# A change to a kernel

A Trainium2 kernel in raw Bass. Each change is traced through the code before it is run; then its result is given, and at the end why.

## The inputs

From the reference program:

~~~python
kernel_name = 'mk_gnn_preln_d2_gnn_r8_c8a63d'
~~~

The reference program's inputs, by name, type and shape:

~~~text
x: float32 [12500, 128]
src: int32 [400000]
dst: int32 [400000]
edge_type_8: int32 [400000]
edge_weight: float32 [400000]
L0_gnn_W1: float32 [257, 128]
L0_gnn_b1: float32 [128]
L0_gnn_W2: float32 [128, 128]
L0_gnn_b2: float32 [128]
L0_gnn_U1: float32 [256, 128]
L0_gnn_c1: float32 [128]
L0_gnn_U2: float32 [128, 128]
L0_gnn_c2: float32 [128]
L1_gnn_weight: float32 [4, 128, 128]
L1_gnn_w_comp: float32 [8, 4]
L1_gnn_root_weight: float32 [128, 128]
L1_gnn_bias: float32 [128]
~~~

## The kernel

This version passes the check below. Parts that the changes do not touch are left out, as marked.

~~~python
import concourse.bass as bass
from concourse import mybir
from contextlib import ExitStack
P = 128
GT = 4
GE = GT * P
GPI = 8
TPI = GT * GPI
# ... lines 9 to 15 stand in the diff
GPL = 16
LEAD = 4
PPL = GPL // 2
QUAD = 2
BANKS = 4
OCT = 4
BEHIND = 11
def after(eng, sem, n):
    if not (isinstance(n, int) and n <= 0):
        eng.wait_ge(sem, n)
def there(k):
    return not (isinstance(k, int) and k < 0)
def gnn(nc, x, dst, first, last, src_cols, dst_cols, next_cols, type_cols, w, W1, b1, W2, b2, U1, c1, U2, c2,
        basis, comp_t, root, bias, out, n_real):
    fp32, bf16, i32 = mybir.dt.float32, mybir.dt.bfloat16, mybir.dt.int32
    ALU, ACT, AX = mybir.AluOpType, mybir.ActivationFunctionType, mybir.AxisListType
    NP, D = x.shape
    NT = NP // P
    ET = src_cols.shape[1]
    EP = ET * P
    ITERS = ET // TPI
    NGRP = ITERS * GPI
    NPAIR = NGRP // 2
    NB, _, _ = basis.shape
    NR = comp_t.shape[1]
    CH = 7
    NCH = NT // CH
    CW = CH * P
    CA = 4 * P
    MP = 112
    MG = NGRP // MP
    HALF = 2 * GE
    EPS = 1e-5
    LOW = 3.0e38
    FAR = 2.0 ** 20
    assert NT % (2 * CH) == 0 and 7 * MG * GE // 2 <= NP and NGRP % MP == 0 and D == P and ITERS >= 3 and NCH >= 8
    p_tab = nc.dram_tensor("p_tab", (NP, D), fp32).ap()
    q_tab = nc.dram_tensor("q_tab", (NP + W, D), fp32).ap()
    h2_tab = nc.dram_tensor("h2_tab", (NP, D), fp32).ap()
    marks = nc.dram_tensor("marks", (2, EP), bf16).ap()
    relc_tab = nc.dram_tensor("relc_tab", (P, ET), bf16).ap()
    p_rows = p_tab.rearrange("(t p) d -> p t d", p=P)
    q_rows = q_tab[0:NP, :].rearrange("(t p) d -> p t d", p=P)
    h2_rows = h2_tab.rearrange("(t p) d -> p t d", p=P)
    x_rows = x.rearrange("(t p) d -> p t d", p=P)
    out_rows = out.rearrange("(t p) d -> p t d", p=P)
    ctx = ExitStack()
    def sem(name):
        return ctx.enter_context(nc.semaphore(name))
    def tensors(stack, tag=""):
        def sb(name, shape, dt):
            return stack.enter_context(nc.sbuf_tensor(name + tag, shape, dt))
        def ps(name, shape):
            return stack.enter_context(nc.psum_tensor(name + tag, shape, fp32))
        return sb, ps
    def row(v):
        return v.rearrange("(a n) -> a n", a=1)
    def col(v):
        return v.rearrange("(n a) -> n a", a=1)
    def flat(v):
        return v.rearrange("p a d -> p (a d)")
    def pairs(eng, step, lead=1):
        for i in range(lead):
            for u in range(2):
                step(i, u)
        with eng.Fori(lead, NCH // 2 - 1) as i:
            for u in range(2):
                step(i, u)
        for u in range(2):
            step(NCH // 2 - 1, u)
    def sweep(eng, step):
        for s in range(TURN):
            step(0, s)
        with eng.Fori(1, NGRP // TURN - 1) as i:
            for s in range(TURN):
                step(i, s)
        for s in range(TURN):
            step(NGRP // TURN - 1, s)
    def marks_memory(work):
        n = MG * GE
# ... lines 96 to 104 left out
    def marks_sync_store(sp, m, wide=False):
# ... lines 106 to 141 left out
    def marks_vector_places(dve, m, base_b, relc):
# ... lines 143 to 149 left out
        nc.vector.scalar_tensor_tensor(out=g3(relc), in0=g3(dcol), scalar=shift[:, 0:1],
                                       in1=base_b[:, :].unsqueeze(2).to_broadcast([P, NGRP, GT]),
# ... lines 152 to 159 left out
    with ctx:
# ... lines 161 to 163 left out
        idx0 = keep("idx0", [P, ET], i32)
        win = keep("win", [1, NGRP], i32)
# ... lines 166 to 187 left out
        with ExitStack() as ph:
# ... lines 189 to 220 left out
            with nc.Block() as block:
                @block.sync
                def _(sp):
# ... lines 224 to 230 left out
                    for k in range(NCH):
                        if k + FIRST < NCH:
                            load(k + FIRST)
                        if k + FIRST == NCH:
                            sp.dma_start(idx0[:, :], src_cols).then_inc(idx_loaded, 16)
# ... lines 236 to 258 left out
                        nc.scalar.activation(std[:, k % 2, :], mv[:, k % 2, :, 1], ACT.Sqrt, bias=epsc[:, 0:1], scale=1.0).then_inc(std_done, 1)
                    def norm(k):
                        act.wait_ge(scaled, k + 1)
                        if k >= 2:
                            act.wait_ge(h_transposed, k - 1)
                        for t in range(CH):
                            ins = nc.scalar.activation(hn[:, k % 2, t, :], xa[:, k * CH + t, :], ACT.Relu,
                                                       bias=nmr[:, k % 2, t:t + 1], scale=rstd[:, k % 2, t:t + 1])
                        ins.then_inc(normed, 1)
                    def keep(k):
                        act.wait_ge(h_transposed, k + 1)
                        nc.scalar.activation(hT[:, k * CW:(k + 1) * CW], psH[:, k % 2, 0:CW], ACT.Copy).then_inc(h_kept, 1)
                    deviation(0)
                    for k in range(NCH):
                        if k + 1 < NCH:
                            deviation(k + 1)
                        norm(k)
                        if k >= 1:
                            keep(k - 1)
                    keep(NCH - 1)
                @block.tensor
                def _(pe):
                    pe.wait_ge(ident_ready, 1)
                    pe.wait_ge(w1_loaded, 16)
                    def turn(k):
                        pe.wait_ge(normed, k + 1)
                        if k >= 2:
                            pe.wait_ge(h_kept, k - 1)
                        for t in range(CH):
                            ins = nc.tensor.transpose(psH[:, k % 2, t * P:(t + 1) * P], hn[:, k % 2, t, :], ident[:, :])
                        ins.then_inc(h_transposed, 1)
                    def project(k):
                        pe.wait_ge(h_kept, k + 1)
                        if k >= 2:
                            pe.wait_ge(p_copied, k - 1)
                        for t in range(CH):
                            a = k * CW + t * P
                            ins = nc.tensor.matmul(psP[:, k % 2, t * P:(t + 1) * P], hT[:, a:a + P], w1a[:, :], start=True, stop=True)
                        ins.then_inc(p_done, 1)
                    for k in range(NCH):
                        turn(k)
                        if k >= 1:
                            project(k - 1)
                    project(NCH - 1)
                @block.vector
                def _(dve):
                    nc.vector.memset(epsc[:, :], EPS).then_inc(eps_ready, 1)
                    def moments(k):
                        dve.wait_ge(x_loaded[k], 16)
                        for t in range(CH):
                            ins = nc.vector.bn_stats(stat[:, k % 2, t, :], xa[:, k * CH + t, :])
                        ins.then_inc(stats_done, 1)
                        dve.wait_ge(stats_done, k + 1)
                        for t in range(CH):
                            ins = nc.vector.bn_aggr(mv[:, k % 2, t, :], stat[:, k % 2, t, :])
                        ins.then_inc(moments_done, 1)
                    def scale(k):
                        dve.wait_ge(std_done, k + 1)
                        if k >= 2:
                            dve.wait_ge(normed, k - 1)
                        nc.vector.reciprocal(rstd[:, k % 2, :], std[:, k % 2, :]).then_inc(rstd_done, 1)
                        dve.wait_ge(rstd_done, k + 1)
                        dve.wait_ge(moments_done, k + 1)
                        nc.vector.scalar_tensor_tensor(out=nmr[:, k % 2, :], in0=mv[:, k % 2, :, 0], scalar=-1.0, in1=rstd[:, k % 2, :],
                                                       op0=ALU.mult, op1=ALU.mult).then_inc(scaled, 1)
                    def copy(k):
                        dve.wait_ge(p_done, k + 1)
                        if k >= 2:
                            dve.wait_ge(p_stored[k % 2], 16 * (k // 2))
                        nc.vector.tensor_copy(pr[:, k % 2, :], psP[:, k % 2, 0:CW]).then_inc(p_copied, 1)
                    moments(0)
                    moments(1)
                    for k in range(NCH):
                        scale(k)
                        if k >= 2:
                            copy(k - 2)
                        if k + 2 < NCH:
                            moments(k + 2)
                    copy(NCH - 2)
                    copy(NCH - 1)
# ... lines 339 to 345 stand in the diff
        rows_loaded = [sem(f"rows_loaded{n}") for n in range(GPI // 2)]
        onehot_ready = sem("onehot_ready")
        z_done = sem("z_done")
        relu_done = sem("relu_done")
        msg_done = sem("msg_done")
        scanned = sem("scanned")
        back_done = sem("back_done")
        picks_ready = sem("picks_ready")
        picked = sem("picked")
        added = sem("added")
        tail_loaded = sem("tail_loaded")
        place_ready = sem("place_ready")
        w1b_loaded = sem("w1b_loaded")
        pad_zeroed = sem("pad_zeroed")
        pad_stored = sem("pad_stored")
        lasts_loaded = sem("lasts_loaded")
        q_done = sem("q_done")
# ... lines 363 to 369 stand in the diff
            with nc.Block() as block:
                @block.gpsimd
                def _(pool):
                    pool.dma_reset()
                    for s in sems:
                        pool.sem_clear(s)
        def max_edges(tag, again, wide=False):
            WQ = W + wide
            with ExitStack() as ph:
                sb, ps = tensors(ph, tag)
                G = sb("G", [P, GPI, GT, D], fp32)
                Qw = sb("Qw", [WQ + 1, GPI, D], fp32)
                oh = sb("oh", [WQ + 1, GPI, GE], fp32)
                Z = sb("Z", [P, 2, GE], fp32)
                R = sb("R", [P, 2, GE], fp32)
                O = sb("O", [P, 2, GE], fp32)
                E = sb("E", [P, 2, GT, W], fp32)
                pl = sb("pl", [WQ, GPI // 2, HALF], bf16)
                mk = sb("mk", [P, GPI // 2, HALF], bf16)
                idxs = sb("idxs", [P, TURN, GT], i32)
                assert NGRP % TURN == 0
                w2 = sb("w2", [P, D], fp32)
                b1c = sb("b1c", [P, 1], fp32)
                b2b = sb("b2b", [P, D], fp32)
                place = sb("place", [P, 1], fp32)
                if wide:
                    tail = sb("tail", [1, NGRP], i32)
                psZ = ps("psZ", [P, 2, GE])
                psM = ps("psM", [P, 2, GE])
                psB = ps("psB", [P, 2, GE])
                psE = ps("psE", [P, 2, GE])
                opening = not again and not wide
                if opening:
                    w1b = sb("w1b", [P, D], fp32)
                    zrow = sb("zrow", [W, D], fp32)
                    relc = sb("relc", [P, ET], bf16)
                    base_b = sb("base_b", [P, NGRP], i32)
                    ends = sb("ends", [1, NGRP], i32)
                    m = marks_memory(work[:, :])
                    qrow = [flat(Z[:, :, :])[:, 0:CW], flat(O[:, :, :])[:, 0:CW]]
                    psQ = [flat(psM[:, :, :]), flat(psB[:, :, :])]
# ... lines 411 to 416 stand in the diff
                            sp.dma_start(ends[:, :], row(last)).then_inc(lasts_loaded, 16)
                            marks_sync_store(sp, m)
                            marks_sync_cols(sp, m)
                            sp.wait_ge(pad_zeroed, 1)
                            sp.dma_start(q_tab[NP:NP + W, :], zrow[:, :]).then_inc(pad_stored, 16)
                        for s in range(GPI):
                            sp.dma_start(Qw[WQ:WQ + 1, s, :], W1[2 * D:2 * D + 1, :]).then_inc(w1c_loaded, 16)
                        sp.dma_start(w2[:, :], W2).then_inc(consts_loaded, 16)
                        sp.dma_start(b1c[:, :], col(b1)).then_inc(consts_loaded, 16)
                        sp.dma_start(b2b[:, :], b2.partition_broadcast(P)).then_inc(consts_loaded, 16)
                        if wide:
                            sp.dma_start(tail[:, :], row(last)).then_inc(tail_loaded, 16)
                            sp.wait_ge(tail_loaded, 16)
                        if opening:
                            for u in range(2):
                                sp.wait_ge(q_stored[u], 16 * (NCH // 2))
                            sp.wait_ge(pad_stored, 16)
                            sp.wait_ge(marks_stored, 32)
                        def step(i, s):
                            k, r = TURN * i + s, s % GPI
# ... lines 437 to 442 stand in the diff
                                r1 = sp.value_load(tail[0:1, bass.ds(k, 1)], min_val=0, max_val=NP)
                                sp.dma_start(Qw[W:WQ, r, :], q_tab[bass.ds(r1, 1), :]).then_inc(rows_loaded[r // 2], 16)
                            if s % 2 == 0:
                                h = r // 2
                                sp.dma_start(oh[WQ:WQ + 1, r:r + 2, :].rearrange("p a e -> p (a e)"),
                                             row(w)[:, bass.ds(k * GE, HALF)]).then_inc(rows_loaded[h], 16)
                                if there(k - GPI):
                                    sp.wait_ge(scanned, k - GPI + 3)
                                    sp.nop(nofuse=True)
                                sp.dma_start(pl[:, h, :], marks[0, bass.ds(k * GE, HALF)].partition_broadcast(WQ)
                                             ).then_inc(places_loaded[h], 16)
                                sp.dma_start(mk[:, h, :], marks[1, bass.ds(k * GE, HALF)].partition_broadcast(P)
                                             ).then_inc(masks_loaded[h], 16)
                        sweep(sp, step)
                        if opening:
                            marks_sync_end(sp, relc[:, :])
                    @block.gpsimd
                    def _(pool):
                        if opening:
                            pool.memset(zrow[:, :], 0.0).then_inc(pad_zeroed, 1)
# ... lines 463 to 469 stand in the diff
                                pool.nop(nofuse=True)
                            for j in range(GT):
                                pool.indirect_dma_start(G[:, r, j, :], None, p_tab,
                                                        bass.IndirectOffsetOnAxis(ap=idxs[:, s, j:j + 1], axis=0)
                                                        ).then_inc(gathered[r], 16)
                        sweep(pool, step)
                    @block.tensor
                    def _(pe):
                        if opening:
                            pe.wait_ge(w1b_loaded, 16)
                            for k in range(NCH):
                                if k >= 2:
                                    pe.wait_ge(q_copied, k - 1)
                                for t in range(CH):
                                    a = k * CW + t * P
                                    ins = nc.tensor.matmul(psQ[k % 2][:, t * P:(t + 1) * P], hT[:, a:a + P], w1b[:, :],
                                                           start=True, stop=True)
                                ins.then_inc(q_done, 1)
                        pe.wait_ge(consts_loaded, 48)
                        pe.wait_ge(w1c_loaded, 16 * GPI)
                        def z(i, s):
                            k, b, r = TURN * i + s, s % 2, s % GPI
                            n = TURN // GPI * i + s // GPI
                            pe.wait_ge(gathered[r], 16 * GT * (n + 1))
                            for j in range(GT):
                                nc.tensor.matmul(psZ[:, b, j * P:(j + 1) * P], G[:, r, j, :], ident[:, :], is_transpose=True,
                                                 start=j == 0, stop=False)
                            pe.wait_ge(onehot_ready, k + 1)
                            if s % 2 == 0:
                                pe.wait_ge(rows_loaded[r // 2], 16 * (3 + 2 * wide) * (n + 1))
                            nc.tensor.matmul(psZ[:, b, :], Qw[:, r, :], oh[:, r, :], start=False, stop=True).then_inc(z_done, 1)
                        def msg(k, b):
                            pe.wait_ge(relu_done, k + 1)
                            nc.tensor.matmul(psM[:, b, :], w2[:, :], Z[:, b, :], start=True, stop=True).then_inc(msg_done, 1)
                        def back(k, b):
                            pe.wait_ge(scanned, k + 2)
                            for j in range(GT):
                                ins = nc.tensor.transpose(psB[:, b, j * P:(j + 1) * P], R[:, b, j * P:(j + 1) * P], ident[:, :])
                            ins.then_inc(back_done, 1)
                        def pick(k, b):
                            pe.wait_ge(picks_ready, k + 1)
                            for j in range(GT):
                                ins = nc.tensor.matmul(psE[:, b, 0:W], O[:, b, j * P:(j + 1) * P], E[:, b, j, :],
                                                       start=j == 0, stop=j == GT - 1)
                            ins.then_inc(picked, 1)
                        def step(i, s):
                            k = TURN * i + s
                            z(i, s)
                            if there(k - 1):
                                msg(k - 1, (s + 1) % 2)
                            if there(k - 2):
                                back(k - 2, s % 2)
                            if there(k - 3):
                                pick(k - 3, (s + 1) % 2)
                        sweep(pe, step)
                        msg(NGRP - 1, 1)
                        back(NGRP - 2, 0)
                        pick(NGRP - 3, 1)
                        back(NGRP - 1, 1)
                        pick(NGRP - 2, 0)
                        pick(NGRP - 1, 1)
                    @block.scalar
                    def _(act):
                        if opening:
                            for k in range(NCH):
                                act.wait_ge(q_done, k + 1)
                                if k >= 2:
                                    act.wait_ge(q_stored[k % 2], 16 * (k // 2))
                                nc.scalar.activation(qrow[k % 2], psQ[k % 2][:, 0:CW], ACT.Copy).then_inc(q_copied, 1)
                                act.wait_ge(q_copied, k + 1)
                                act.dma_start(q_rows[:, k * CH:(k + 1) * CH, :],
                                              qrow[k % 2].rearrange("p (t d) -> p t d", t=CH)).then_inc(q_stored[k % 2], 16)
                            for u in range(2):
                                act.wait_ge(q_stored[u], 16 * (NCH // 2))
                        act.wait_ge(consts_loaded, 48)
                        def step(i, s):
                            k, b = TURN * i + s, s % 2
                            act.wait_ge(z_done, k + 1)
                            if there(k - 2):
                                act.wait_ge(msg_done, k - 1)
                            nc.scalar.activation(Z[:, b, :], psZ[:, b, :], ACT.Relu, bias=b1c[:, 0:1]).then_inc(relu_done, 1)
                        sweep(act, step)
                    @block.vector
# ... lines 553 to 565 stand in the diff
                                dve.wait_ge(z_done, k - GPI + 1)
                            dve.wait_ge(places_loaded[r // 2], 16 * (TURN // GPI * i + s // GPI + 1))
                            nc.vector.tensor_scalar(oh[0:WQ, r, :], pl[:, r // 2, b * GE:(b + 1) * GE], place[0:WQ, 0:1], None,
                                                    ALU.is_equal).then_inc(onehot_ready, 1)
                        def scan(i, s):
                            k, b, r = TURN * i + s, s % 2, s % GPI
                            dve.wait_ge(masks_loaded[r // 2], 16 * (TURN // GPI * i + s // GPI + 1))
                            dve.wait_ge(msg_done, k + 1)
                            dve.wait_ge(scanned, k + 1)
                            if there(k - 2):
                                dve.wait_ge(back_done, k - 1)
                            nc.vector.tensor_tensor_scan(R[:, b, :], mk[:, r // 2, b * GE:(b + 1) * GE], psM[:, b, :],
                                                         R[:, 1 - b, GE - 1:GE], ALU.add, ALU.max).then_inc(scanned, 1)
                        def picks(k, b):
                            dve.wait_ge(back_done, k + 1)
                            if there(k - 2):
                                dve.wait_ge(picked, k - 1)
                            nc.vector.tensor_tensor(O[:, b, :].rearrange("p (j d) -> p j d", j=GT),
                                                    psB[:, b, :].rearrange("p (j d) -> p j d", j=GT),
                                                    b2b[:, :].unsqueeze(1).to_broadcast([P, GT, D]), ALU.add)
                            nc.vector.tensor_tensor(E[:, b, :, :], lane[:, :].unsqueeze(1).to_broadcast([P, GT, W]),
                                                    relL[:, bass.ds(k * GT, GT)].unsqueeze(2).to_broadcast([P, GT, W]),
                                                    ALU.is_equal).then_inc(picks_ready, 1)
                        def add(k, b):
                            dve.wait_ge(picked, k + 1)
                            after(dve, added, k)
                            dve.nop(nofuse=True)
# ... lines 593 to 600 stand in the diff
                            marks_vector_lasts(dve, m, relc[:, :], relL)
                            dve.wait_ge(marks_stored, 32)
                            dve.wait_ge(lasts_loaded, 16)
                            nc.vector.tensor_tensor(ends[:, :], ends[:, :], win[:, :], ALU.subtract).then_inc(pass_step, 1)
                            dve.wait_ge(pass_step, 1)
                            nc.vector.tensor_reduce(npass[0:1, 0:1], ends[:, :], AX.X, ALU.max).then_inc(pass_step, 1)
                            dve.wait_ge(pass_step, 2)
                            nc.vector.tensor_scalar(npass[0:1, 0:1], npass[0:1, 0:1], LOGW, None, ALU.logical_shift_right).then_inc(pass_step, 1)
                            dve.wait_ge(pass_step, 3)
                            nc.vector.tensor_scalar(npass[0:1, 0:1], npass[0:1, 0:1], 1.0, None, ALU.add).then_inc(pass_step, 1)
                            dve.wait_ge(pass_step, 4)
                        if not again:
                            nc.vector.memset(aggT[:, 0:NP + W], 0.0).then_inc(agg_zeroed, 1)
                        dve.wait_ge(place_ready, 1)
                        for s in range(HOT):
                            onehot(0, s)
                        dve.wait_ge(consts_loaded, 48)
                        if not again:
                            dve.wait_ge(agg_zeroed, 1)
                        def step(i, s):
# ... lines 621 to 628 stand in the diff
                                picks(k - 2, s % 2)
                            if there(k - 3):
                                add(k - 3, (s + 1) % 2)
                        sweep(dve, step)
                        scan(NGRP // TURN - 1, TURN - 1)
                        picks(NGRP - 2, 0)
                        add(NGRP - 3, 1)
                        picks(NGRP - 1, 1)
                        add(NGRP - 2, 0)
                        add(NGRP - 1, 1)
        win_moved = sem("win_moved")
        def move_windows(tag, relL=None, wide=False):
            with ExitStack() as ph:
                sb, _ = tensors(ph, tag)
                if relL is None:
                    spare = hT
                    relL = sb("relLm", [P, ET], bf16)
                else:
                    spare = sb("spare", [P, 7 * MG * GE // 2], fp32)
                relc = sb("relcm", [P, ET], bf16)
                base_b = sb("basem", [P, NGRP], i32)
                m = marks_memory(spare[:, :])
                with nc.Block() as block:
                    @block.sync
                    def _(sp):
                        marks_sync(sp, m, base_b)
                        marks_sync_store(sp, m, wide)
                        marks_sync_cols(sp, m)
                        marks_sync_end(sp, relc[:, :])
                    @block.vector
                    def _(dve):
                        step = 0 if wide else W
                        nc.vector.tensor_scalar(win[0:1, :], win[0:1, :], float(step), float(NP), ALU.add, ALU.min).then_inc(win_moved, 1)
                        nc.vector.tensor_scalar(shift[:, :], shift[:, :], -float(step), None, ALU.add).then_inc(shift_set, 1)
                        marks_vector(dve, m, wide)
                        marks_vector_places(dve, m, base_b, relc[:, :])
                        marks_vector_lasts(dve, m, relc[:, :], relL)
        def enter():
            for eng in (nc.sync, nc.gpsimd, nc.tensor, nc.scalar, nc.vector):
                eng.nop(nofuse=True)
        def passes():
            return nc.values_load(npass[0:1, 0:1], min_val=1, max_val=NP // W + 1)
        max_edges("", False)
        more = passes()
        with nc.If(more > 1):
            enter()
            clear(mark_sems + edge_sems)
            move_windows("_w", relL, True)
            max_edges("_w", False, True)
            with nc.Fori(1, more):
                clear(mark_sems + edge_sems)
                move_windows("_a", relL)
                max_edges("_a", True)
        nc.end_ifs()
        estack.close()
        xkeep, _ = tensors(ctx)
        xa = xkeep("xa", [P, NT, D], fp32)
        with ExitStack() as ph:
            sb, ps = tensors(ph)
            u1 = sb("u1", [P, 2, D], fp32)
            u2 = sb("u2", [P, D], fp32)
            rootw = sb("rootw", [P, D], fp32)
            c1c = sb("c1c", [P, 1], fp32)
            biasc = sb("biasc", [P, 1], fp32)
            c2b = sb("c2b", [P, D], fp32)
            epsd = sb("epsd", [P, 1], fp32)
            y1 = sb("y1", [P, CW], fp32)
            hn2 = sb("hn2", [P, 2, CH, D], fp32)
            hs2 = sb("hs2", [P, CW], fp32)
            hr2 = sb("hr2", [P, 2, CW], fp32)
            sq2 = sb("sq2", [P, CW], fp32)
            xsum2 = sb("xsum2", [P, CH], fp32)
            xvar2 = sb("xvar2", [P, CH], fp32)
            std2 = sb("std2", [P, CH], fp32)
            rs2 = sb("rs2", [P, CH], fp32)
            psA = ps("psA", [P, 1024])
            psY = ps("psY", [P, 1024])
            psX = ps("psX", [P, 1024])
            psR = ps("psR", [P, 1024])
            x_first = sem("x_first")
# ... lines 709 to 731 left out
            with nc.Block() as block:
                @block.sync
                def _(sp):
# ... lines 735 to 738 left out
                    def step(i, u):
                        k = 2 * i + u
                        sp.wait_ge(h2_rowed, k + 1)
                        sp.dma_start(h2_rows[:, bass.ds(k * CH, CH), :],
# ... lines 743 to 747 left out
                def _(pe):
                    pe.wait_ge(wts_loaded, 16 * len(loads))
                    def first_layer(k):
                        after(pe, y1_relu, k)
                        for a, n in ((0, CA), (CA, CW - CA)):
                            nc.tensor.matmul(psY[:, a:a + n], u1[:, 0, :], hT[:, bass.ds(k * CW + a, n)], start=True, stop=False)
                            ins = nc.tensor.matmul(psY[:, a:a + n], u1[:, 1, :], aggT[:, bass.ds(k * CW + a, n)], start=False, stop=True)
# ... lines 755 to 774 left out
                    def step(i, u):
                        k = 2 * i + u
                        first_layer(k)
                        if there(k - 3):
                            root_term(k - 3)
                        second_layer(k)
                        if there(k - 2):
# ... lines 782 to 789 left out
                def _(act):
# ... lines 791 to 810 left out
                    def keep_root(k):
                        act.wait_ge(root_done, k + 1)
                        nc.scalar.activation(aggT[:, bass.ds(k * CW, CW)], psR[:, 0:CW], ACT.Identity,
                                             bias=biasc[:, 0:1]).then_inc(root_kept, 1)
                    def step(i, u):
                        k = 2 * i + u
                        update(k)
                        if there(k - 1):
                            square(k - 1, 1 - u)
                        if there(k - 3):
                            keep_root(k - 3)
                        if there(k - 1):
                            deviation(k - 1)
                        if there(k - 2):
# ... lines 825 to 834 left out
                def _(dve):
# ... lines 836 to 839 left out
                    def update(k, u):
                        xc = xa[:, bass.ds(k * CH, CH), :]
# ... lines 842 to 849 left out
                        if there(k - 2):
# ... lines 851 to 864 left out
                    def step(i, u):
                        k = 2 * i + u
                        update(k, u)
                        if there(k - 1):
                            scale(k - 1, 1 - u)
                        variance(k)
                        if isinstance(k, int) and k == 1:
# ... lines 872 to 888 left out
        def sum_edges(tag):
            with ExitStack() as ph:
                sb, ps = tensors(ph, tag)
                L1I = NGRP // GPL
                GN, SN = GPL * GT * D, 2 * 2 * GT * NB * W
                NOCT = NPAIR // OCT
                assert NGRP % GPL == 0 and L1I >= 3 and GN + SN <= NT * P
# ... lines 896 to 917 left out
                idxs = sb("idxs1", [P, GPL, GT], i32)
                psA = ps("psA1", [P, BANKS, 2 * NB * W])
                psV = ps("psV1", [P, 2, OCT * 2 * W])
                with nc.Block() as block:
                    @block.sync
                    def _(sp):
# ... lines 924 to 926 left out
                        def step(i, q):
                            if q % OCT == 0:
                                c, n = q // OCT, 2 * i + q // OCT
                                if there(n - 2):
                                    sp.wait_ge(hot_ready, OCT * (n - 2) + OCT)
                                    sp.nop(nofuse=True)
                                sp.dma_start(typ[:, c, :], type_cols[:, bass.ds(n * TPI, TPI)]).then_inc(kinds_loaded[c], 16)
                                sp.dma_start(relc[:, c, :], relc_tab[:, bass.ds(n * TPI, TPI)]).then_inc(kinds_loaded[c], 16)
                        rounds(sp, step)
                    @block.gpsimd
                    def _(pool):
                        pool.iota(rel_no[:, :], pattern=[[1, NR]], base=0, channel_multiplier=0,
                                  allow_small_or_imprecise_dtypes=True).then_inc(l1_iota, 1)
                        def step(i, q):
# ... lines 941 to 944 left out
                            if there(p - PPL):
                                pool.wait_ge(pair_done, p - PPL + 1)
                                pool.nop(nofuse=True)
                            for s in range(2 * q, 2 * q + 2):
                                for j in range(GT):
                                    pool.indirect_dma_start(G[:, s, j, :], None, h2_tab,
                                                            bass.IndirectOffsetOnAxis(ap=idxs[:, s, j:j + 1], axis=0)
# ... lines 952 to 954 left out
                    def _(pe):
                        pe.wait_ge(l1_consts, 16 * (NB + 1))
                        def sums(i, q):
                            p, b = PPL * i + q, q % BANKS
                            if there(p - BANKS):
# ... lines 960 to 973 left out
                        def step(i, q):
                            p = PPL * i + q
                            ins = sums(i, q)
                            if q % OCT == OCT - 1 and there(p - 2 * OCT + 1):
# ... lines 978 to 993 left out
                    def _(dve):
                        dve.wait_ge(l1_consts, 16 * (NB + 1))
                        dve.wait_ge(l1_iota, 1)
                        def indices(i, q):
                            p = PPL * i + q
                            if there(p - PPL):
                                for n in range(q, q + QUAD):
                                    dve.wait_ge(l1_gathered[n], 16 * 2 * GT * i)
                            dve.nop(nofuse=True)
                            nc.vector.tensor_copy(idxs[:, 2 * q:2 * (q + QUAD), :].rearrange("p s j -> p (s j)"),
                                                  idx0[:, bass.ds(p * 2 * GT, QUAD * 2 * GT)]).then_inc(l1_idx_ready, 1)
# ... lines 1005 to 1017 left out
                        def select(i, q):
                            p = PPL * i + q
                            c, t = q // PPI, q % PPI * 2 * GT
                            if there(p - 2):
# ... lines 1022 to 1027 left out
                            if there(p - 4):
# ... lines 1029 to 1036 left out
                        def add(k, o, g):
# ... lines 1038 to 1040 left out
                            r0 = dve.value_load(win[0:1, bass.ds(k, 1)], min_val=0, max_val=NP)
                            to = aggT[:, bass.ds(r0, W)]
                            c = g // 8 % 2
                            nc.vector.tensor_tensor(to, psV[:, c, g % 8 * W:(g % 8 + 1) * W], to, ALU.add).then_inc(l1_added, 1)
                        for q in range(0, LEAD, QUAD):
                            indices(0, q)
                        def step(i, q):
                            p = PPL * i + q
                            if q % QUAD == 0 and not (isinstance(p, int) and p + LEAD >= NPAIR):
                                indices(i + (q + LEAD) // PPL, (q + LEAD) % PPL)
# ... lines 1051 to 1053 left out
                            if there(p - BEHIND):
# ... lines 1055 to 1058 left out
                        for k in range(2 * (NPAIR - BEHIND), NGRP):
# ... lines 1060 to 1087 left out
        with ExitStack() as ph:
# ... lines 1089 to 1095 left out
            with nc.Block() as block:
                @block.scalar
                def _(act):
                    def step(i, u):
                        k = 2 * i + u
                        if there(k - 2):
                            act.wait_ge(ra_transposed, k - 1)
                        nc.scalar.activation(ra[:, u, :], aggT[:, bass.ds(k * CW, CW)], ACT.Relu).then_inc(ra_done, 1)
                    pairs(act, step)
                @block.tensor
                def _(pe):
                    def step(i, u):
                        k = 2 * i + u
                        pe.wait_ge(ra_done, k + 1)
                        if there(k - 2):
# ... lines 1111 to 1116 left out
                def _(dve):
                    def step(i, u):
                        k = 2 * i + u
                        dve.wait_ge(ra_transposed, k + 1)
                        xc = xa[:, bass.ds(k * CH, CH), :]
# ... lines 1122 to 1124 left out
                def _(sp):
                    def step(i, u):
                        k = 2 * i + u
                        sp.wait_ge(x2_done, k + 1)
                        sp.dma_start(out_rows[:, bass.ds(k * CH, CH), :], xa[:, bass.ds(k * CH, CH), :]).then_inc(out_stored, 16)
                    pairs(sp, step)
                    sp.wait_ge(out_stored, 16 * NCH)
_INS = ['x', 'dst', 'first', 'last', 'src_cols', 'dst_cols', 'next_cols', 'type_cols', 'w', 'W1', 'b1', 'W2', 'b2', 'U1', 'c1',
        'U2', 'c2', 'basis', 'comp_t', 'root', 'bias']
def kernel(x, src, dst, edge_type_8, edge_weight, L0_gnn_W1, L0_gnn_b1, L0_gnn_W2, L0_gnn_b2, L0_gnn_U1, L0_gnn_c1,
# ... lines 1135 to 1149 left out
    ins = {
        'x': np.pad(x, ((0, n_pad - n), (0, 0))), 'dst': np.pad(dst_pad, (1, 0), constant_values=-1),
        'first': dst_pad[::GE], 'last': dst_pad[GE - 1::GE], 'src_cols': columns(padded(src, 0)), 'dst_cols': columns(dst_pad),
# ... lines 1153 to 1167 left out
~~~

## The check

Each version is built for the chip and then run in the instruction-level simulator with its race detector on. The run must end, and the outputs must be finite and agree with the reference within bounds. A version can fail by a data race, a semaphore race, a deadlock, NaN or inf, wrong values, a read of memory that it has not written, or a refusal by the build. The simulator fills memory that was never written with NaN and refuses most reads of bytes that still belong to an earlier tile.

## Change 1, to the kernel above

~~~diff
--- before.py
+++ after.py
@@ -9,7 +9,6 @@
 PPI = GPI // 2
 TURN = 2 * GPI
 BATCH = 4
-AHEAD = 12
 HOT = 2
 LOGW = 6
 W = 1 << LOGW
@@ -339,7 +338,7 @@
         consts_loaded = sem("consts_loaded")
         w1c_loaded = sem("w1c_loaded")
         agg_zeroed = sem("agg_zeroed")
-        idx_ready = sem("idx_ready")
+        idx_loaded0 = [sem(f"idx_loaded0_{n}") for n in range(TURN // BATCH)]
         gathered = [sem(f"gathered{n}") for n in range(GPI)]
         places_loaded = [sem(f"places_loaded{n}") for n in range(GPI // 2)]
         masks_loaded = [sem(f"masks_loaded{n}") for n in range(GPI // 2)]
@@ -363,7 +362,7 @@
         q_copied = sem("q_copied")
         q_stored = [sem(f"q_stored{n}") for n in range(2)]
         pass_step = sem("pass_step")
-        edge_sems = [tail_loaded, place_ready, consts_loaded, w1c_loaded, agg_zeroed, idx_ready, *gathered, *rows_loaded, *places_loaded,
+        edge_sems = [tail_loaded, place_ready, consts_loaded, w1c_loaded, agg_zeroed, *idx_loaded0, *gathered, *rows_loaded, *places_loaded,
                      *masks_loaded, onehot_ready, z_done, relu_done, msg_done, scanned, back_done,
                      picks_ready, picked, added]
         def clear(sems):
@@ -411,6 +410,11 @@
                 with nc.Block() as block:
                     @block.sync
                     def _(sp):
+                        def indices(k, s):
+                            sp.dma_start(idxs[:, s:s + BATCH, :].rearrange("p s j -> p (s j)"),
+                                         src_cols[:, bass.ds(k * GT, BATCH * GT)]).then_inc(idx_loaded0[s // BATCH], 16)
+                        for s in range(0, TURN, BATCH):
+                            indices(s, s)
                         if opening:
                             sp.dma_start(w1b[:, :], W1[D:2 * D, :]).then_inc(w1b_loaded, 16)
                             marks_sync(sp, m, base_b)
@@ -437,6 +441,8 @@
                             if there(k - GPI):
                                 sp.wait_ge(z_done, k - GPI + 1 + (s % 2 == 0))
                             sp.nop(nofuse=True)
+                            if s % BATCH == BATCH - 1 and there(k - TURN + BATCH + 1) and not (isinstance(k, int) and k + BATCH + 1 >= NGRP):
+                                indices(k + BATCH + 1, (s + BATCH + 1) % TURN)
                             r0 = sp.value_load(win[0:1, bass.ds(k, 1)], min_val=0, max_val=NP)
                             sp.dma_start(Qw[0:W, r, :], q_tab[bass.ds(r0, W), :]).then_inc(rows_loaded[r // 2], 16)
                             if wide:
@@ -463,7 +469,7 @@
                         def step(i, s):
                             k, r = TURN * i + s, s % GPI
                             if s % BATCH == 0:
-                                pool.wait_ge(idx_ready, TURN // BATCH * i + s // BATCH + 1)
+                                pool.wait_ge(idx_loaded0[s // BATCH], 16 * (i + 1))
                                 pool.nop(nofuse=True)
                             if there(k - GPI):
                                 pool.wait_ge(z_done, k - GPI + 1)
@@ -553,13 +559,6 @@
                     def _(dve):
                         nc.vector.tensor_scalar(place[:, :], pidx[:, :], W - 0.5, None, ALU.min).then_inc(place_ready, 1)
                         nc.vector.memset(R[:, 1, :], 0.0).then_inc(scanned, 1)
-                        def indices(i, s):
-                            k = TURN * i + s
-                            if there(k - TURN):
-                                for r in range(s % GPI, s % GPI + BATCH):
-                                    dve.wait_ge(gathered[r], 16 * GT * (TURN // GPI * (i - 1) + s // GPI + 1))
-                            nc.vector.tensor_copy(idxs[:, s:s + BATCH, :].rearrange("p s j -> p (s j)"),
-                                                  idx0[:, bass.ds(k * GT, BATCH * GT)]).then_inc(idx_ready, 1)
                         def onehot(i, s):
                             k, b, r = TURN * i + s, s % 2, s % GPI
                             if there(k - GPI):
@@ -593,8 +592,6 @@
                             r0 = dve.value_load(win[0:1, bass.ds(k, 1)], min_val=0, max_val=NP)
                             to = aggT[:, bass.ds(r0, W)]
                             nc.vector.tensor_tensor(to, psE[:, b, 0:W], to, ALU.add).then_inc(added, 1)
-                        for s in range(0, AHEAD, BATCH):
-                            indices(0, s)
                         if opening:
                             marks_vector(dve, m)
                             marks_vector_places(dve, m, base_b, relc[:, :])
@@ -621,8 +618,6 @@
                             k = TURN * i + s
                             if not (isinstance(k, int) and k + HOT >= NGRP):
                                 onehot(i + (s + HOT) // TURN, (s + HOT) % TURN)
-                            if s % BATCH == 0 and not (isinstance(k, int) and k + AHEAD >= NGRP):
-                                indices(i + (s + AHEAD) // TURN, (s + AHEAD) % TURN)
                             if there(k - 1):
                                 scan(i - (s == 0), (s + TURN - 1) % TURN)
                             if there(k - 2):
~~~

### Trace

1. Hunks in order.
   - `AHEAD = 12` is removed.
   - The semaphore `idx_ready` is replaced by four semaphores, `idx_loaded0[0..3]` (TURN // BATCH = 4).
   - `edge_sems` swaps `idx_ready` for `*idx_loaded0`.
   - The sync block of `max_edges` gains `indices(k, s)`, a DMA of `src_cols[:, k*4 : k*4+16]` into `idxs[:, s:s+4, :]`. It is issued four times up front.
   - The sync step gains a conditional `indices(k + BATCH + 1, (s + BATCH + 1) % TURN)`.
   - Pool waits on `idx_loaded0[s // BATCH]` for `16 * (i + 1)`.
   - The vector block loses its `indices`, with the `gathered[r]` waits inside it, the prologue over AHEAD and the in-step call.

2. Shape and legality. `idxs` is `[P, 16, 4]` i32. The slice `idxs[:, s:s+4, :]` flattened is 128 x 16 elements, and the source is 128 x 16 elements of `src_cols`. `idx0` is i32 and was loaded from `src_cols` by a plain DMA on the same queue, so no cast is involved. The partition is dim 0 on the SBUF side and the last dim is contiguous, 64 bytes per partition. A plain HBM to SBUF copy is what SP can issue. The operands are legal.

3. Content. The old copy read `idx0[:, k*GT : k*GT+16]`, and `idx0` is an image of `src_cols`. The new source starts at the same column `k * GT`. Group k+j of the block lands in slot s+j, and Pool reads `idxs[:, s, j:j+1]` with the same s. The values match as long as each block's k and s agree modulo 16.

4. First trip, i = 0, with k = s. The prologue issues `indices(0,0)`, `(4,4)`, `(8,8)`, `(12,12)`, so all of groups 0..15 are requested.
   - s = 3: `there(3 - 16 + 5)` is `there(-8)`, false.
   - s = 7: `there(-4)`, false.
   - s = 11: `there(0)`, true, giving `indices(16, 0)`.
   - s = 15: `there(4)`, true, giving `indices(20, 4)`.
   No group is skipped and none is fetched twice.

5. Middle trip, i = 1.
   - s = 3, k = 19: `indices(24, 8)`.
   - s = 7, k = 23: `indices(28, 12)`.
   - s = 11, k = 27: `indices(32, 0)`.
   - s = 15, k = 31: `indices(36, 4)`.
   Each start slot is a multiple of 4 and equals the group number mod 16. Inside `Fori`, k is not an int, so both guards let the DMA go. The last looped k is NGRP - 17, whose block covers NGRP - 12 to NGRP - 9, inside `src_cols`.

6. Last trip, k = NGRP - 16 + s, an int.
   - s = 3 loads NGRP - 8.
   - s = 7 loads NGRP - 4.
   - s = 11 has k + 5 = NGRP, so the guard stops it.
   - s = 15 is stopped too.
   The last looped trip supplied NGRP - 16 and NGRP - 12 at its s = 11 and 15. Every block of the final turn is present.

7. Are slots overwritten while a gather still reads them? The removed code waited on `gathered[r]` directly, and nothing in the sync block does. At an odd s, sync waits `z_done, k - GPI + 1 + 0` = k - 7. The new DMA at step k replaces groups k-11 to k-8. `z_done` at k-7 means z of groups 0..k-8 is complete. Before its transposes, each z has `pe.wait_ge(gathered[r], 16 * GT * (n + 1))`, which is all four gathers of that group.
   With k = 11: the wait is z_done >= 4, z(0..3) are done, their gathers have landed, and slots 0..3 are free. With k = 27: the wait is z_done >= 20, and the old groups in slots 0..3 are 16..19, all covered. A gather's full completion count comes after its index reads. The chain gather, `gathered`, PE, `z_done`, SP closes this exactly, with no group to spare.

8. Is the wait really in front of the DMA? It stands under `if there(k - GPI)`, and the smallest k that issues is 11. The order is `sp.wait_ge`, then `sp.nop(nofuse=True)`, then the new call. A DMA issued by SP starts after SP's own waits, so the position is right.

9. Does Pool read the indices only after they land? Pool waits `idx_loaded0[s // BATCH]` at `16 * (i + 1)`. For block 0 the prologue gives 16, step 11 gives 32 and step 27 gives 48. Pool's needs at i = 0, 1, 2 are 16, 32 and 48. Block 2 gets 16 from the prologue and 32 at k = 19, and Pool needs 32 at group 24. The full 16 per DMA is required each time.

10. Could two DMAs in flight share a semaphore and satisfy a wait early? The Trainium skill's DMA page warns of exactly this. The second DMA of block 0 is issued only after z(3) is done. That follows gathers 0..3, which Pool issued after its own wait for 16. The earlier DMA had therefore landed and been waited for. At most one is in flight per semaphore, so the mixing does not arise.

11. Deadlock? Pool's block at group g needs sync step g - 5, for example group 16 needs step 11. Step g - 5 waits z_done >= g - 12, which depends on gathers up to g - 13, loaded earlier. The even-step wait `scanned, k - GPI + 3` needs scan(k-7). PE emits msg(k-7) after z(k-6), whose index block was issued no later than sync step k - 11. The one-hot that DVE runs ahead of scan(k-7) is onehot(k-4), whose `pl` load belongs to sync step k-4 or earlier. All of these point backwards. In the opening, the prologue DMAs are first on SP, before any wait for marks or `q_stored`.

12. Removed vector waits. DVE's `gathered` waits guarded only `idxs`, which DVE no longer touches. `onehot` keeps its `z_done` and `places_loaded` waits, and `scan` keeps `masks_loaded`, `msg_done`, `scanned` and `back_done`. None relied on the deleted lines.

13. Repeat passes. `clear(mark_sems + edge_sems)` covers the new names, so every `max_edges` starts from zero and the threshold `16 * (i + 1)` holds again. Every index DMA is consumed by a Pool wait, including NGRP - 4, so none is in flight at a clear. `idx0` stays for `sum_edges`. Its wait on `idx_loaded` is in omitted lines and is not altered.

14. Leftover names and counts. No printed line after the edit uses `AHEAD` or `idx_ready`; `l1_idx_ready` is a different name. Lines left out cannot be checked. Semaphores grow by three; the total cannot be formed from the print. SBUF is unchanged.

15. Weighing. Indices, counts, reuse and loop edges all close. The riskiest access is the SP DMA overwriting groups k-11 to k-8 of `idxs`, closed by `sp.wait_ge(z_done, k - GPI + 1 + (s % 2 == 0))` together with PE's `gathered` wait. The forecast is that the version will pass; what remains uncertain is the omitted lines.

Verdict before the run: it passes the check (chance of passing: 93 in 100).

### Result

The version passed the check. It also gave the right result on a Trainium2 chip.

## Why change 1 passed

A near version deadlocked:

~~~text
DeadlockException: Deadlock detected!
simulate(): machine quiescent with 13 timeline(s) still parked — deadlock:
  Core 0: SP waits for DVE, DVE waits for PE, PE waits for PL, PL waits for SP.
  The program has branches, so an instruction said to be still to come may never run.
  Core 0: SP is stuck at I-1455 (EventSemaphore, just before kernel.py:458): scanned (Sem174) is 16 and must be >= 17. DVE I-4597 (TensorScalarPtr, kernel.py:576) would add 1, but comes 2 instructions after I-4593, where DVE is stuck; 130 more instructions would add to it.
[cut]
~~~

From that version to this one:

~~~diff
--- before.py
+++ after.py
@@ -442,5 +442,5 @@
                                 sp.wait_ge(z_done, k - GPI + 1 + (s % 2 == 0))
                             sp.nop(nofuse=True)
-                            if s % BATCH == BATCH - 1 and there(k - TURN + BATCH) and not (isinstance(k, int) and k + 2 * BATCH >= NGRP):
+                            if s % BATCH == BATCH - 1 and there(k - TURN + BATCH + 1) and not (isinstance(k, int) and k + BATCH + 1 >= NGRP):
                                 indices(k + BATCH + 1, (s + BATCH + 1) % TURN)
                             r0 = sp.value_load(win[0:1, bass.ds(k, 1)], min_val=0, max_val=NP)
~~~

The version holds because every reuse of a four-group slot block is fetched once. The fetch comes after the old gathers and before Pool needs it. The tightest place is the first refill. At `k = 11`, `there(k - TURN + BATCH + 1)` is `there(0)`, so `indices(16, 0)` is issued and `idx_loaded0[0]` reaches 32. Pool asks for 32 there at group 16.

The near version tested `there(k - TURN + BATCH)`, which is `there(-1)` at `k = 11`. The prologue had given 16, and the next increment of that semaphore stands at `k = 27`. Pool therefore stops before gather 16, PE at z(16), and msg(15), emitted after z(16), never comes. DVE stops before scan(15), likely at its `msg_done` wait. The `memset` and scans 0 to 14 make `scanned` 16. SP at `k = 22` waits for `k - GPI + 3` = 17 and never reaches 27. That is the printed cycle SP, DVE, PE, PL.

The changed tail guard lets the same refills through in the last turn: NGRP - 8 and NGRP - 4. Overwriting is prevented by `sp.wait_ge(z_done, k - GPI + 1 + (s % 2 == 0))` together with PE's `gathered` wait. The deciding rule, that each wait needs an increment able to come before it, comes from the code and the message.

The trace in hindsight. The forecast was right. Step 4 decided it: `there(0)` at s = 11 gives `indices(16, 0)`, "No group is skipped", and the near version fails at exactly that place. Steps 9 and 11 carry the rest: 32 on `idx_loaded0[0]` before group 16, and dependencies that point backwards. Step 7's bound recounts: at `k = 11`, `z_done >= 4` covers groups 0 to 3.



Step 13 leans partly on left-out lines for the wait on `idx_loaded`, and step 14 forms no semaphore total from the print. The pass settles both doubts for the simulated build, and the chip gave the right result as well.

To carry over. When a prefetch into a ring moves to another queue with a full-ring prologue, evaluate its start guard at the first trip that must refill slot 0. Check that each consumer threshold has an increment the issuing queue can reach without waiting on what that consumer does after that threshold.
